# A change to a kernel

A Trainium2 kernel in Tile. Each change is traced through the code before it is run; then its result is given, and at the end why.

## The inputs

From the reference program:

~~~python
kernel_name = 'mk_rec_standalone_d1_rec_9f20fc'
def setup_inputs(seed: int = 0):
    np.random.seed(seed)
    _w = jnp.asarray
    def _rec_inputs():
        import jax
        import jax.numpy as jnp
        _rk = jax.random.key(seed)
        r_sparse_embedding = -9.29491e-06 + 0.100016 * jax.random.normal(jax.random.fold_in(_rk, 1), (1024, 39, 64), jnp.float32)
        return r_sparse_embedding
    r_sparse_embedding = _rec_inputs()
    def _L0_rec_setup():
        import jax, jax.numpy as jnp
        import numpy as np
        B, F, E = (2048, 39, 64)
        HID = [64, 64, 64]
        def _cin_layer(Xk, X0, W, b):
            O = W.shape[0]
            Hk, Fdim = (Xk.shape[1], X0.shape[1])
            Wr = W.reshape(O, Hk, Fdim)
            return jnp.einsum('bhe,bfe,ohf->boe', Xk, X0, Wr) + b[None, :, None]
        key = jax.random.key(seed)
        ks = jax.random.split(key, 10)
        x = jax.random.normal(ks[0], (B, F, E), dtype=jnp.float32) * 0.1
        in0, in12 = (F * F, F * HID[0])
        W0 = jax.random.normal(ks[1], (HID[0], in0), dtype=jnp.float32) * 0.02
        b0 = jnp.zeros((HID[0],), dtype=jnp.float32)
        W1 = jax.random.normal(ks[2], (HID[1], in12), dtype=jnp.float32) * 0.02
        b1 = jnp.zeros((HID[1],), dtype=jnp.float32)
        W2 = jax.random.normal(ks[3], (HID[2], in12), dtype=jnp.float32) * 0.02
        b2 = jnp.zeros((HID[2],), dtype=jnp.float32)
        fc_w = jax.random.normal(ks[4], (1, sum(HID)), dtype=jnp.float32) * 0.05
        fc_b = jnp.zeros((1,), dtype=jnp.float32)
        return {'sparse_embedding': x, 'W0': W0, 'b0': b0, 'W1': W1, 'b1': b1, 'W2': W2, 'b2': b2, 'fc_w': fc_w, 'fc_b': fc_b}
    _L0_rec_all = _L0_rec_setup()
    _L0_rec_in = {k: v for k, v in _L0_rec_all.items() if k in ('W0', 'b0', 'W1', 'b1', 'W2', 'b2', 'fc_w', 'fc_b', )}
    del _L0_rec_all
    return {
        "r_sparse_embedding": r_sparse_embedding,
        "L0_rec_W0": _L0_rec_in["W0"],
        "L0_rec_b0": _L0_rec_in["b0"],
        "L0_rec_W1": _L0_rec_in["W1"],
        "L0_rec_b1": _L0_rec_in["b1"],
        "L0_rec_W2": _L0_rec_in["W2"],
        "L0_rec_b2": _L0_rec_in["b2"],
        "L0_rec_fc_w": _L0_rec_in["fc_w"],
        "L0_rec_fc_b": _L0_rec_in["fc_b"],
    }
~~~

## The kernel

This version passes the check below.

~~~python
from contextlib import ExitStack
import concourse.bass as bass
import concourse.tile as tile
from concourse import mybir
from concourse._compat import with_exitstack
F32 = mybir.dt.float32
I32 = mybir.dt.int32
AF = mybir.ActivationFunctionType
ALU = mybir.AluOpType
AX = mybir.AxisListType
B, F, E, H = 1024, 39, 64, 64
FH = F * H
NG = 3
K = NG * F
STEP = (0, 15, 9, 6)
BASE = (0, 3, 5, 20)
LAST = 11
EXTRA = (None, 6, 17, 28)
NX = 11
HR = 64
PAIRS = ((0, 1), (0, 2), (0, 3), (1, 2), (2, 3), (1, 3))
NPAIR = len(PAIRS)
ORDER = (0, 1, 3, 2, 4, 5)
NCHUNK = NPAIR + 1
MM = 512
SUB = 1024
BLK = 2048
NA = 10
NQ = NA // 2
NW = 20
BB = BLK // E
SB = SUB // E
NBLK = B // BB
FT = F + 1
NTAB = 3
_dist = sorted(
    min(d % F, -d % F)
    for i, k in PAIRS
    for j in range(NG)
    for d in [(STEP[k] - STEP[i]) * j + BASE[k] - BASE[i]]
)
assert sorted(_dist + [LAST]) == list(range(1, F // 2 + 1))
assert max(2 * s + b for s, b in zip(STEP, BASE)) < F
assert K + NX == 128 and EXTRA[1:] == tuple(6 + LAST * i for i in range(3))
@with_exitstack
def cin_kernel(ctx: ExitStack, tc: tile.TileContext, x, w0t, b0, w1, b1, w2, b2, fc_w, fc_b, out):
    nc = tc.nc
    PSUM = bass.MemoryType.PSUM
    DRAM = bass.MemoryType.DRAM
    const = ctx.enter_context(tc.tile_pool(name="const", bufs=1))
    dram = ctx.enter_context(tc.tile_pool(name="dram", bufs=1, space=DRAM))
    prods = ctx.enter_context(tc.tile_pool(name="prods", bufs=4))
    psum = ctx.enter_context(tc.tile_pool(name="psum", bufs=8, space=PSUM))
    ctx.enter_context(tc.manual_schedule())
    xv = x.rearrange("b f e -> f b e")
    xd = [dram.tile([2 * FT, BLK], F32, name=f"xd{k}") for k in range(NTAB)]
    xh = [dram.tile([FT, SUB], F32, name=f"xh{k}") for k in range(2)]
    def bank(name):
        return psum.tile([128, MM], F32, name=name, tag="po")
    def load(n, engine=nc.sync):
        first = n % 2 * FT
        engine.dma_start(
            xd[n // 2 % NTAB][first : first + F].rearrange("f (b e) -> f b e", e=E),
            xv[:, n * BB : (n + 1) * BB, :],
        )
    def gather_rows(dst, table, k):
        nc.gpsimd.indirect_dma_start(
            dst, None, table, bass.IndirectOffsetOnAxis(ap=lists[:, k : k + 1], axis=0)
        )
    def roll(n):
        for i in range(4):
            k = n % 2 * 4 + i
            gather_rows(rt[n % 2][:, i], xd[n // 2 % NTAB][: FT if k < 4 else 2 * FT], k)
    def roll_half(n):
        for k, dst in enumerate((ut, vt)):
            gather_rows(dst[n // 2 % 2], xd[n // 2 % NTAB], 8 + k)
    wa = const.tile([128, NCHUNK, 2 * H], F32, name="wa")
    fc = const.tile([H, 2], F32, name="fc")
    v2 = const.tile([128, 2, H], F32, name="v2")
    bias = const.tile([H, 2], F32, name="bias")
    b0s = const.tile([H, 1], F32, name="b0s")
    fc0s = const.tile([128, 1], F32, name="fc0s")
    fcb = const.tile([1, 1], F32, name="fcb")
    wfin = const.tile([H + F, 1], F32, name="wfin")
    kfin = const.tile([1, 1], F32, name="kfin")
    lists = const.tile([128, 10], I32, name="lists")
    rt = [const.tile([128, 4, BLK], F32, name=f"r{k}") for k in range(2)]
    ut = [const.tile([128, BLK], F32, name=f"u{k}") for k in range(2)]
    vt = [const.tile([128, BLK], F32, name=f"v{k}") for k in range(2)]
    both = const.tile([128, F * FT], F32, name="both")
    pairs = const.tile([128, NCHUNK, 128], F32, name="pairs")
    unit = const.tile([128, 128], F32, name="unit")
    def product(n, c, cols=slice(0, BLK), p=None):
        if p is None:
            p = prods.tile([128, BLK], F32, name="p", tag="p")
        if c < NPAIR:
            i, k = PAIRS[c]
            r = rt[n % 2]
            nc.vector.tensor_tensor(p[:, cols], r[:, i, cols], r[:, k, cols], ALU.mult)
        else:
            nc.vector.tensor_tensor(p, ut[n // 2 % 2], vt[n // 2 % 2], ALU.mult)
        return p
    prep = tc.tile_pool(name="prep", bufs=1)
    with prep as prep:
        w2s = prep.tile([128, FH // 2], F32, name="w2s")
        w1s = prep.tile([128, FH // 2], F32, name="w1s")
        w0s = prep.tile([128, NW * H], F32, name="w0s")
        part = prep.tile([FT, 4 * NA, H], F32, name="part")
        fcrow = prep.tile([128, 3 * H], F32, name="fcrow")
        column = prep.tile([128, 2, 32], F32, name="column")
        fc2 = prep.tile([128, H], F32, name="fc2")
        ones = prep.tile([16, 2, 128], F32, name="ones")
        warm = prep.tile([1, 1], F32, name="warm")
        place = prep.tile([128, 1], I32, name="place")
        apart = prep.tile([128, 128], I32, name="apart")
        shifts = prep.tile([128, 3, 3], F32, name="shifts")
        parity = prep.tile([128, 1], I32, name="parity")
        mask = prep.tile([128, 2], F32, name="mask")
        nc.vector.memset(fcrow, 0.0)
        nc.vector.memset(ones, 1.0)
        nc.vector.memset(fc2, 0.0)
        nc.vector.memset(v2, 0.0)
        nc.vector.memset(warm, 0.0)
        w0v = w0t.rearrange("b a h -> b (a h)")
        layers = fc_w.rearrange("o (k h) -> h (o k)", h=H)
        nc.sync.dma_start(fcrow[0::32], fc_w.to_broadcast([4, 3 * H]))
        nc.scalar.dma_start(w2s, w2.rearrange("o (s n) -> (o s) n", s=2))
        def load_half(k):
            nc.scalar.dma_start(
                xh[k][0:F].rearrange("f (b e) -> b f e", e=E), x[k * SB : (k + 1) * SB]
            )
        load_half(0)
        for s, n in enumerate((NW, F - NW)):
            nc.scalar.dma_start(
                w0s[H * s : H * s + F, 0 : n * H], w0v[:, s * NW * H : (s * NW + n) * H]
            )
        for s in range(2):
            nc.scalar.dma_start(
                w1s[H * s : H * s + H], w1[:, s * FH // 2 : (s + 1) * FH // 2]
            )
        load_half(1)
        nc.gpsimd.iota(place, pattern=[[0, 1]], base=0, channel_multiplier=1)
        for i in range(3):
            for k, by in enumerate((STEP[i + 1], BASE[i + 1], EXTRA[i + 1] - K)):
                nc.gpsimd.memset(shifts[:, k, i : i + 1], float(by))
        for k in range(2):
            nc.gpsimd.dma_start(xh[k][F:FT].rearrange("r (p c) -> p r c", c=128), ones[0:8, 0:1])
        nc.gpsimd.iota(apart, pattern=[[1, 128]], base=0, channel_multiplier=-1)
        nc.scalar.copy(warm, warm)
        pv = [bank("pv") for _ in range(2)]
        pt = [bank("pt") for _ in range(2)] + pv
        idle = bank("idle")
        pw = [bank("pw") for _ in range(2)]
        def spin(n=1, cols=MM // 2):
            for _ in range(n):
                nc.tensor.matmul(
                    idle[:, 0:cols],
                    nc.const_aps.tensor(1.0, (128, 128), F32),
                    nc.const_aps.tensor(1.0, (128, cols), F32),
                    start=True,
                    stop=True,
                )
        spin(4)
        spin(1, MM // 4)
        tmp = prep.tile([128, 16], F32, name="tmp")
        wide = prep.tile([128, 5, 3], F32, name="wide")
        fields_of = prep.tile([128, 6], F32, name="fields_of")
        third = prep.tile([128, 1], I32, name="third")
        used = [0]
        def new():
            used[0] += 1
            return tmp[:, used[0] - 1 : used[0]]
        def step(x, at, by, out=None):
            out = new() if out is None else out
            nc.vector.tensor_scalar(out, x, at, by, ALU.is_ge, ALU.mult)
            return out
        def fused(out, x, scalar, y, op0, op1):
            nc.vector.scalar_tensor_tensor(out, x, scalar, y, op0, op1)
        row, f0, j, extra, t, half, q = new(), new(), new(), new(), new(), new(), new()
        field = [fields_of[:, i : i + 1] for i in range(6)]
        nc.vector.tensor_scalar(third, place, 171, None, ALU.mult)
        nc.vector.tensor_copy(row, place)
        nc.vector.tensor_scalar(parity, place, 1, None, ALU.bitwise_and)
        nc.vector.tensor_scalar(third, third, 9, None, ALU.logical_shift_right)
        for s in range(2):
            nc.vector.tensor_scalar(mask[:, s : s + 1], parity, s, None, ALU.is_equal)
        step(row, K, 1.0, extra)
        nc.vector.tensor_copy(f0, third)
        nc.vector.tensor_scalar(wide[:, 3], shifts[:, 2], row, None, ALU.add)
        fused(j, f0, -float(NG), row, ALU.mult, ALU.add)
        nc.vector.tensor_scalar(wide[:, 0], shifts[:, 1], f0, None, ALU.add)
        nc.vector.tensor_scalar(field[0], f0, float(F), None, ALU.min)
        for quad in range(4):
            rows = slice(32 * quad, 32 * quad + 32)
            at = 2 * H + 16 * quad
            nc.vector.transpose(
                column[rows, 0], fcrow[rows, at : at + 16].unsqueeze(2).to_broadcast([32, 16, 2])
            )
        nc.vector.tensor_scalar(fc2[:, 0::32], mask, column[:, 0, 0:1], None, ALU.mult)
        for quad in range(4):
            rows = slice(32 * quad, 32 * quad + 32)
            at = H + quad % 2 * 32
            nc.vector.transpose(column[rows, 1], fcrow[rows, at : at + 32])
        fused(wide[:, 1], shifts[:, 0], j, wide[:, 0], ALU.mult, ALU.add)
        step(wide[:, 1], F, -float(F), wide[:, 2])
        nc.vector.tensor_tensor(wide[:, 1], wide[:, 1], wide[:, 2], ALU.add)
        nc.vector.tensor_tensor(wide[:, 4], wide[:, 3], wide[:, 1], ALU.subtract)
        fused(fields_of[:, 1:4], wide[:, 4], extra, wide[:, 1], ALU.mult, ALU.add)
        nc.vector.tensor_copy(lists[:, 0:4], fields_of[:, 0:4])
        nc.vector.tensor_scalar(lists[:, 4:8], fields_of[:, 0:4], float(FT), None, ALU.add)
        nc.gpsimd.memset(pairs, 0.0)
        bothv = both.rearrange("p (a b) -> p a b", b=FT)
        nc.gpsimd.memset(bothv[0:H, :, F], 0.0)
        def load_ones(k):
            nc.gpsimd.dma_start(xd[k][F::FT].rearrange("r (p c) -> p r c", c=128), ones)
        load_ones(0)
        nc.vector.tensor_scalar(unit, apart, 0, None, ALU.is_equal)
        halves = [slice(0, SUB), slice(SUB, BLK)]
        for k, cols in enumerate(halves):
            for i in range(3):
                gather_rows(rt[0][:, i, cols], xh[k], i)
            if not k:
                load(1, nc.gpsimd)
        for k, cols in enumerate(halves):
            nc.sync.dma_start(xd[0][0:F, cols], xh[k][0:F])
        gather_rows(rt[0][:, 3], xd[0][:FT], 3)
        blocks = prep.tile([128, 2, 320], F32, name="blocks")
        w2v = w2s.rearrange("p (h f) -> p h f", f=F)
        for k in range(2):
            for u in range(4):
                f0 = u // 2 * 19 + k * 10
                nc.tensor.matmul(
                    pv[k][32 * u : 32 * u + 32, 0:320],
                    fc2[:, u % 2 * 32 : u % 2 * 32 + 32],
                    w2v[:, :, f0 : f0 + 10],
                    start=True,
                    stop=True,
                )
        for s in range(2):
            for k in range(NW // 2):
                n = min(128, (F - NW * s) * H - k * 128)
                nc.tensor.transpose(
                    pw[s][0:n, k * FT : k * FT + F],
                    w0s[H * s : H * s + F, k * 128 : k * 128 + n],
                    unit[H * s : H * s + F, H * s : H * s + F],
                )
        for k in range(2):
            nc.vector.transpose(
                blocks[:, k].rearrange("p (f h) -> p f h", h=32),
                pv[k][:, 0:320].rearrange("p (h f) -> p f h", f=10),
            )
        v2c = blocks.rearrange("h k (f j) -> h (k f) j", j=32)[:, :, 0]
        for s in range(2):
            rows = slice(H * s, H * s + H)
            nc.scalar.copy(v2[rows, s, F:FT], column[rows, 1, 0:1])
        for s in range(2):
            rows = slice(H * s, H * s + H)
            nc.vector.tensor_copy(v2[rows, s, 0:20], v2c[0:H])
            nc.scalar.copy(v2[rows, s, 20:F], v2c[H:128, 1:20])
        step(row, HR, 1.0, half)
        fused(q, half, -float(HR), row, ALU.mult, ALU.add)
        nc.vector.tensor_tensor(field[4], q, step(q, F, -float(F)), ALU.add)
        nc.vector.tensor_tensor(field[4], field[4], step(q, 56, 11.0), ALU.add)
        nc.vector.tensor_scalar(field[5], q, float(F), None, ALU.min)
        fused(t, q, -50.0, step(q, 45, 1.0), ALU.add, ALU.mult)
        for y in (t, step(q, 50, -float(F)), step(q, 56, -6.0)):
            nc.vector.tensor_tensor(field[5], field[5], y, ALU.add)
        nc.vector.tensor_scalar(half, half, float(FT), None, ALU.mult)
        nc.vector.tensor_scalar(lists[:, 8:10], fields_of[:, 4:6], half, None, ALU.add)
        roll_half(0)
        roll(1)
        nc.sync.dma_start(fc0s[H:128], layers[:, 0:1])
        nc.sync.dma_start(b0s, b0.rearrange("(h o) -> h o", o=1))
        for k, t in enumerate((b1, b2)):
            nc.sync.dma_start(bias[:, k : k + 1], t.rearrange("(h o) -> h o", o=1))
            nc.sync.dma_start(fc[:, k : k + 1], layers[:, k + 1 : k + 2])
        nc.sync.dma_start(fcb, fc_b.rearrange("(p o) -> p o", o=1))
        for k in (1, 2):
            load_ones(k)
        load(2, nc.gpsimd)
        load(3, nc.gpsimd)
        copies = (nc.vector.tensor_copy, nc.scalar.copy)
        for k, (a, n) in enumerate(((0, NW), (NW, F - NW))):
            for t in range(2):
                m = (n + 1 - t) // 2
                src = pw[k][H * t : H * t + H, 0 : m * FT].rearrange("h (a b) -> h a b", b=FT)
                copies[k](bothv[0:H, a + t : a + t + 2 * m - 1 : 2, 0:F], src[:, :, 0:F])
        spin()
        w1v = w1s.rearrange("o (h f) -> o h f", f=F)
        groups = [(k, min(NA * k, F - NA)) for k in range(4)]
        for k, a in groups:
            nc.tensor.matmul(
                pt[k][:, 0 : 32 * NA],
                v2.rearrange("o s b -> o (s b)"),
                w1v[:, :, a : a + NA],
                start=True,
                stop=True,
            )
        spin()
        for k, a in groups:
            slots = part[:, NA * k : NA * k + NA].rearrange("b (j t) h -> b t j h", t=2)
            for s in range(2):
                copies[k % 2](
                    slots[:, :, :, 32 * s : 32 * s + 32],
                    pt[k][H * s : H * s + FT, 0 : 32 * NA].rearrange(
                        "b (h t j) -> b t j h", t=2, h=32
                    ),
                )
        turns = pw + pt[0:2]
        for k, a in groups:
            for j in range(NQ):
                nc.tensor.transpose(
                    turns[k][:, j * FT : j * FT + FT],
                    part[:, NA * k + 2 * j : NA * k + 2 * j + 2].rearrange("b a h -> b (a h)"),
                    unit[0:FT, 0:FT],
                )
        for k, a in groups:
            for t in range(2):
                lo = max(NA * k, a + NQ * t)
                n = a + NQ * t + NQ - lo
                copies[k % 2](
                    both[H:128, lo * FT : (lo + n) * FT],
                    turns[k][H * t : H * t + H, (NQ - n) * FT : NQ * FT],
                )
        spin(2)
        first = [prods.tile([128, BLK], F32, name="p", tag="p") for _ in range(3)]
    def weight_rows(c):
        def put(at, by, n, a, b, sa, sb, twice=True):
            out = pairs[:, c, at : at + by * (n - 1) + 1 : by]
            def diagonal(p, q, sp, sq):
                at, by = p * FT + q, sp * FT + sq
                return both[:, at : at + by * (n - 1) + 1 : by]
            if twice:
                nc.vector.tensor_tensor(
                    out, diagonal(a, b, sa, sb), diagonal(b, a, sb, sa), ALU.add
                )
            else:
                nc.scalar.copy(out, diagonal(a, b, sa, sb))
        if c == NPAIR:
            put(0, 1, F, 0, 0, 1, 1, False)
            put(39, 1, 6, 0, F, 1, 0, False)
            put(45, 1, 5, 6, 34, 1, 1)
            put(50, 1, 6, 11, 0, 1, 1)
            put(56, 1, 6, 28, 0, 1, 1)
            nc.vector.tensor_copy(pairs[:, c, HR:], pairs[:, c, 0:HR])
            return
        i, k = PAIRS[c]
        if i == 0:
            put(K, 1, NX, EXTRA[k], F, 1, 0, False)
        elif k - i == 1:
            put(K, 1, NX, EXTRA[i], EXTRA[k], 1, 1)
        for j in range(NG):
            a, b = STEP[i] * j + BASE[i], STEP[k] * j + BASE[k]
            cuts = sorted({0, F - a, F - b, F})
            for lo, hi in zip(cuts, cuts[1:]):
                put(NG * lo + j, NG, hi - lo, (a + lo) % F, (b + lo) % F, 1, 1)
    turned = []
    def weight_turn(c):
        place = len(turned) % 4 * 128
        if not place:
            tr = bank("tr")
        else:
            tr = turned[-1]
        turned.append(tr)
        at = slice(place, place + 128)
        nc.tensor.transpose(tr[:, at], pairs[:, c], unit)
        nc.scalar.copy(wa[:, c], tr[:, at])
    work = ctx.enter_context(tc.tile_pool(name="work", bufs=2))
    sums = const.tile([H + F, B], F32, name="sums")
    po, g = {}, {}
    def multiply(n, c, p, quarters=range(BLK // MM)):
        half = c == NPAIR
        for k in (n, n + 1) if half else (n,):
            if k not in po:
                po[k] = [bank("po") for _ in range(BLK // MM)]
        for m in quarters:
            for h in range(2 if half else 1):
                w = slice(h * HR, (h + 1) * HR) if half else slice(0, 128)
                nc.tensor.matmul(
                    po[n + h][m],
                    wa[w, c, :],
                    p[w, bass.ts(m, MM)],
                    start=c == opens[n + h],
                    stop=c == closes[n + h],
                )
    def fields(n):
        g[n] = []
        h = n % 2 * HR
        for m in range(BLK // SUB):
            gt = work.tile([H + F, SUB], F32, name="g", tag="g")
            nc.scalar.copy(gt[H : H + F], ut[n // 2 % 2][h : h + F, bass.ts(m, SUB)])
            g[n].append(gt)
    def finish(n):
        z = [work.tile([H, SUB], F32, name="z", tag="z") for _ in range(BLK // SUB)]
        for m in range(BLK // MM):
            nc.scalar.activation(
                z[m // 2][:, bass.ts(m % 2, MM)], po[n][m][H:128], AF.Identity, bias=fc0s[H:128]
            )
        for m in range(BLK // MM):
            at = bass.ts(m % 2, MM)
            gt = g[n][m // 2]
            nc.vector.scalar_tensor_tensor(
                gt[0:H, at], po[n][m][0:H], b0s, z[m // 2][:, at], ALU.add, ALU.mult
            )
            if m % 2:
                b_at = n * BB + m // 2 * SB
                nc.vector.tensor_reduce(
                    sums[:, b_at : b_at + SB], gt.rearrange("p (b e) -> p b e", e=E), AX.X, ALU.add
                )
    def finish_quarter(n, m):
        t = work.tile([H, MM], F32, name="zq", tag="zq")
        at = bass.ts(m % 2, MM)
        gt = g[n][m // 2][:, at]
        nc.scalar.activation(t, po[n][m][H:128], AF.Identity, bias=fc0s[H:128])
        nc.vector.scalar_tensor_tensor(gt[0:H], po[n][m][0:H], b0s, t, ALU.add, ALU.mult)
        b_at = n * BB + m * MM // E
        nc.vector.tensor_reduce(
            sums[:, b_at : b_at + MM // E], gt.rearrange("p (b e) -> p b e", e=E), AX.X, ALU.add
        )
    def last_weights(pk):
        nc.tensor.matmul(pk[0:F, 0:1], v2[0:H, 0, 0:F], bias[:, 0:1], start=True, stop=True)
        nc.tensor.matmul(pk[0:1, 1:2], bias[:, 0:1], fc[:, 0:1], start=True, stop=False)
        nc.tensor.matmul(pk[0:1, 1:2], bias[:, 1:2], fc[:, 1:2], start=False, stop=True)
        nc.vector.memset(wfin[0:H], 1.0)
        nc.scalar.copy(wfin[H : H + F], pk[0:F, 0:1])
        nc.scalar.activation(kfin, pk[0:1, 1:2], AF.Identity, bias=fcb, scale=float(E))
    AHEAD = 4
    TAIL = 2
    steps = []
    for n in range(0, NBLK, 2):
        steps += [(n, c) for c in ORDER + (NPAIR,)] + [(n + 1, c) for c in ORDER]
    opens, closes, over = {}, {}, {}
    for at, (n, c) in enumerate(steps):
        for k in (n, n + 1) if c == NPAIR else (n,):
            opens.setdefault(k, c)
            closes[k] = c
            over[k] = at
    over = {at: k for k, at in over.items()}
    p = {}
    for k, (n, c) in enumerate(steps[:3]):
        p[n, c] = first[k]
        if k != 1:
            weight_rows(c)
        if not k:
            weight_turn(c)
            spin()
        if k < 2:
            for m in range(2):
                product(n, c, slice(m * MM, (m + 1) * MM), p[n, c])
                if not k and not m:
                    weight_rows(steps[1][1])
        else:
            product(n, c, halves[0], p[n, c])
    for n, c in steps[:3]:
        product(n, c, halves[1], p[n, c])
    n, c = steps[3]
    weight_rows(c)
    p[n, c] = product(n, c)
    for k, (n, c) in enumerate(steps[:3]):
        multiply(n, c, p[n, c], (0,))
        if k < 2:
            weight_turn(steps[k + 1][1])
        multiply(n, c, p[n, c], (1,))
    for at, (n, c) in enumerate(steps[:-TAIL]):
        if c == 0 and 2 <= n and n + 4 < NBLK:
            load(n + 4)
        quarters = range(BLK // MM)
        if at < 3:
            quarters = quarters[2:]
        if at < NPAIR and at > 1:
            multiply(n, c, p[n, c], quarters[:1])
            weight_turn(steps[at + 1][1])
            quarters = quarters[1:]
        multiply(n, c, p.pop((n, c)), quarters)
        if at == NPAIR - 1:
            fields(0)
        if at == NCHUNK + 2:
            last_weights(bank("pk"))
        if at - 1 in over:
            finish(over[at - 1])
            fields(over[at - 1] + 1)
        if at + AHEAD < len(steps):
            n, c = steps[at + AHEAD]
            if at + AHEAD <= NPAIR:
                weight_rows(c)
            p[n, c] = product(n, c)
            if c == ORDER[-1] and n + 2 < NBLK:
                roll(n + 2)
                if n % 2 == 0:
                    roll_half(n + 2)
                if n < 2:
                    load(n + 4, nc.gpsimd)
    for m in range(BLK // MM):
        for n, c in steps[-TAIL:]:
            multiply(n, c, p[n, c], (m,))
        finish_quarter(NBLK - 1, m)
    y = const.tile([1, B], F32, name="y")
    outv = out.rearrange("b o -> o b")
    done = B - MM // E
    for lo, hi in ((0, MM), (MM, done), (done, B)):
        py = bank("py")[0:1, 0 : hi - lo]
        nc.tensor.matmul(py, wfin, sums[:, lo:hi], start=True, stop=True)
        if hi < B:
            nc.scalar.activation(y[:, lo:hi], py, AF.Identity, bias=kfin)
        else:
            nc.vector.tensor_scalar(y[:, lo:hi], py, kfin, None, ALU.add)
    nc.scalar.dma_start(outv[:, 0:done], y[:, 0:done])
    nc.sync.dma_start(outv[:, done:B], y[:, done:B])
def kernel(
    r_sparse_embedding,
    L0_rec_W0,
    L0_rec_b0,
    L0_rec_W1,
    L0_rec_b1,
    L0_rec_W2,
    L0_rec_b2,
    L0_rec_fc_w,
    L0_rec_fc_b,
):
    import numpy as np
    import concourse.bacc as bacc
    from concourse.bass_utils import run_bass_kernel_spmd
    ins = {
        "x": r_sparse_embedding,
        "w0t": np.asarray(L0_rec_W0).reshape(H, F, F).transpose(2, 1, 0),
        "b0": L0_rec_b0,
        "w1": L0_rec_W1,
        "b1": L0_rec_b1,
        "w2": L0_rec_W2,
        "b2": L0_rec_b2,
        "fc_w": L0_rec_fc_w,
        "fc_b": L0_rec_fc_b,
    }
    nc = bacc.Bacc("TRN2", target_bir_lowering=False, num_devices=1)
    arrays, args = {}, []
    for name, a in ins.items():
        a = np.ascontiguousarray(a)
        arrays[f"in_{name}"] = a
        args.append(
            nc.dram_tensor(f"in_{name}", a.shape, mybir.dt.from_np(a.dtype), kind="ExternalInput").ap()
        )
    args.append(nc.dram_tensor("out_y", (B, 1), F32, kind="ExternalOutput").ap())
    with tile.TileContext(nc) as tc:
        cin_kernel(tc, *args)
    r = run_bass_kernel_spmd(nc, [arrays], core_ids=[0])
    return r.results[0]["out_y"]
~~~

## The check

Each version is built for the chip and then run in the instruction-level simulator with its race detector on. The run must end, and the outputs must be finite and agree with the reference within bounds. A version can fail by a data race, a semaphore race, a deadlock, NaN or inf, wrong values, a read of memory that it has not written, or a refusal by the build. The simulator fills memory that was never written with NaN and refuses most reads of bytes that still belong to an earlier tile. Tile gives a tile its slot at its first write; tiles of one tag take their slots in the order in which the code first writes them, while other ready work may be reordered; a deadlock over slots is found when the kernel is built.

## Change 1, to the kernel above

~~~diff
--- before.py
+++ after.py
@@ -106,51 +106,51 @@
         w1s = prep.tile([128, FH // 2], F32, name="w1s")
         w0s = prep.tile([128, NW * H], F32, name="w0s")
         part = prep.tile([FT, 4 * NA, H], F32, name="part")
-        fcrow = prep.tile([128, 3 * H], F32, name="fcrow")
-        column = prep.tile([128, 2, 32], F32, name="column")
+        fc12 = prep.tile([128, 2, H], F32, name="fc12")
+        spread = prep.tile([128, 2, 2, H], F32, name="spread")
         fc2 = prep.tile([128, H], F32, name="fc2")
         ones = prep.tile([16, 2, 128], F32, name="ones")
         warm = prep.tile([1, 1], F32, name="warm")
         place = prep.tile([128, 1], I32, name="place")
         apart = prep.tile([128, 128], I32, name="apart")
         shifts = prep.tile([128, 3, 3], F32, name="shifts")
-        parity = prep.tile([128, 1], I32, name="parity")
-        mask = prep.tile([128, 2], F32, name="mask")
-        nc.vector.memset(fcrow, 0.0)
         nc.vector.memset(ones, 1.0)
         nc.vector.memset(fc2, 0.0)
         nc.vector.memset(v2, 0.0)
         nc.vector.memset(warm, 0.0)
         w0v = w0t.rearrange("b a h -> b (a h)")
         layers = fc_w.rearrange("o (k h) -> h (o k)", h=H)
-        nc.sync.dma_start(fcrow[0::32], fc_w.to_broadcast([4, 3 * H]))
+        nc.sync.dma_start(
+            fc12.rearrange("p k h -> p (k h)"), fc_w[:, H : 3 * H].to_broadcast([128, 2 * H])
+        )
         nc.scalar.dma_start(w2s, w2.rearrange("o (s n) -> (o s) n", s=2))
         def load_half(k):
             nc.scalar.dma_start(
                 xh[k][0:F].rearrange("f (b e) -> b f e", e=E), x[k * SB : (k + 1) * SB]
             )
         load_half(0)
+        for s in range(2):
+            nc.scalar.dma_start(
+                w1s[H * s : H * s + H], w1[:, s * FH // 2 : (s + 1) * FH // 2]
+            )
         for s, n in enumerate((NW, F - NW)):
             nc.scalar.dma_start(
                 w0s[H * s : H * s + F, 0 : n * H], w0v[:, s * NW * H : (s * NW + n) * H]
             )
-        for s in range(2):
-            nc.scalar.dma_start(
-                w1s[H * s : H * s + H], w1[:, s * FH // 2 : (s + 1) * FH // 2]
-            )
         load_half(1)
         nc.gpsimd.iota(place, pattern=[[0, 1]], base=0, channel_multiplier=1)
+        nc.gpsimd.iota(apart, pattern=[[1, 128]], base=0, channel_multiplier=-1)
         for i in range(3):
             for k, by in enumerate((STEP[i + 1], BASE[i + 1], EXTRA[i + 1] - K)):
                 nc.gpsimd.memset(shifts[:, k, i : i + 1], float(by))
         for k in range(2):
             nc.gpsimd.dma_start(xh[k][F:FT].rearrange("r (p c) -> p r c", c=128), ones[0:8, 0:1])
-        nc.gpsimd.iota(apart, pattern=[[1, 128]], base=0, channel_multiplier=-1)
         nc.scalar.copy(warm, warm)
         pv = [bank("pv") for _ in range(2)]
         pt = [bank("pt") for _ in range(2)] + pv
         idle = bank("idle")
         pw = [bank("pw") for _ in range(2)]
+        pu = bank("pu")
         def spin(n=1, cols=MM // 2):
             for _ in range(n):
                 nc.tensor.matmul(
@@ -180,27 +180,23 @@
         field = [fields_of[:, i : i + 1] for i in range(6)]
         nc.vector.tensor_scalar(third, place, 171, None, ALU.mult)
         nc.vector.tensor_copy(row, place)
-        nc.vector.tensor_scalar(parity, place, 1, None, ALU.bitwise_and)
         nc.vector.tensor_scalar(third, third, 9, None, ALU.logical_shift_right)
-        for s in range(2):
-            nc.vector.tensor_scalar(mask[:, s : s + 1], parity, s, None, ALU.is_equal)
         step(row, K, 1.0, extra)
         nc.vector.tensor_copy(f0, third)
         nc.vector.tensor_scalar(wide[:, 3], shifts[:, 2], row, None, ALU.add)
         fused(j, f0, -float(NG), row, ALU.mult, ALU.add)
         nc.vector.tensor_scalar(wide[:, 0], shifts[:, 1], f0, None, ALU.add)
         nc.vector.tensor_scalar(field[0], f0, float(F), None, ALU.min)
-        for quad in range(4):
-            rows = slice(32 * quad, 32 * quad + 32)
-            at = 2 * H + 16 * quad
-            nc.vector.transpose(
-                column[rows, 0], fcrow[rows, at : at + 16].unsqueeze(2).to_broadcast([32, 16, 2])
-            )
-        nc.vector.tensor_scalar(fc2[:, 0::32], mask, column[:, 0, 0:1], None, ALU.mult)
-        for quad in range(4):
-            rows = slice(32 * quad, 32 * quad + 32)
-            at = H + quad % 2 * 32
-            nc.vector.transpose(column[rows, 1], fcrow[rows, at : at + 32])
+        def place_column(out, layer, view):
+            nc.vector.tensor_tensor(
+                spread[:, layer],
+                unit.rearrange(view, s=2),
+                fc12[:, layer].unsqueeze(1).to_broadcast([128, 2, H]),
+                ALU.mult,
+            )
+            nc.vector.tensor_reduce(out, spread[:, layer], AX.X, ALU.add)
+        nc.vector.tensor_scalar(unit, apart, 0, None, ALU.is_equal)
+        place_column(fc2[:, 0::32], 1, "p (h s) -> p s h")
         fused(wide[:, 1], shifts[:, 0], j, wide[:, 0], ALU.mult, ALU.add)
         step(wide[:, 1], F, -float(F), wide[:, 2])
         nc.vector.tensor_tensor(wide[:, 1], wide[:, 1], wide[:, 2], ALU.add)
@@ -214,7 +210,7 @@
         def load_ones(k):
             nc.gpsimd.dma_start(xd[k][F::FT].rearrange("r (p c) -> p r c", c=128), ones)
         load_ones(0)
-        nc.vector.tensor_scalar(unit, apart, 0, None, ALU.is_equal)
+        place_column(v2[:, :, F], 0, "p (s h) -> p s h")
         halves = [slice(0, SUB), slice(SUB, BLK)]
         for k, cols in enumerate(halves):
             for i in range(3):
@@ -236,23 +232,13 @@
                     start=True,
                     stop=True,
                 )
-        for s in range(2):
-            for k in range(NW // 2):
-                n = min(128, (F - NW * s) * H - k * 128)
-                nc.tensor.transpose(
-                    pw[s][0:n, k * FT : k * FT + F],
-                    w0s[H * s : H * s + F, k * 128 : k * 128 + n],
-                    unit[H * s : H * s + F, H * s : H * s + F],
-                )
+        spin(2)
         for k in range(2):
             nc.vector.transpose(
                 blocks[:, k].rearrange("p (f h) -> p f h", h=32),
                 pv[k][:, 0:320].rearrange("p (h f) -> p f h", f=10),
             )
         v2c = blocks.rearrange("h k (f j) -> h (k f) j", j=32)[:, :, 0]
-        for s in range(2):
-            rows = slice(H * s, H * s + H)
-            nc.scalar.copy(v2[rows, s, F:FT], column[rows, 1, 0:1])
         for s in range(2):
             rows = slice(H * s, H * s + H)
             nc.vector.tensor_copy(v2[rows, s, 0:20], v2c[0:H])
@@ -280,12 +266,6 @@
         load(2, nc.gpsimd)
         load(3, nc.gpsimd)
         copies = (nc.vector.tensor_copy, nc.scalar.copy)
-        for k, (a, n) in enumerate(((0, NW), (NW, F - NW))):
-            for t in range(2):
-                m = (n + 1 - t) // 2
-                src = pw[k][H * t : H * t + H, 0 : m * FT].rearrange("h (a b) -> h a b", b=FT)
-                copies[k](bothv[0:H, a + t : a + t + 2 * m - 1 : 2, 0:F], src[:, :, 0:F])
-        spin()
         w1v = w1s.rearrange("o (h f) -> o h f", f=F)
         groups = [(k, min(NA * k, F - NA)) for k in range(4)]
         for k, a in groups:
@@ -296,7 +276,6 @@
                 start=True,
                 stop=True,
             )
-        spin()
         for k, a in groups:
             slots = part[:, NA * k : NA * k + NA].rearrange("b (j t) h -> b t j h", t=2)
             for s in range(2):
@@ -306,14 +285,31 @@
                         "b (h t j) -> b t j h", t=2, h=32
                     ),
                 )
-        turns = pw + pt[0:2]
-        for k, a in groups:
+        turns = [pu] + pt[0:3]
+        def turn_fields(k):
             for j in range(NQ):
                 nc.tensor.transpose(
                     turns[k][:, j * FT : j * FT + FT],
                     part[:, NA * k + 2 * j : NA * k + 2 * j + 2].rearrange("b a h -> b (a h)"),
                     unit[0:FT, 0:FT],
                 )
+        turn_fields(0)
+        turn_fields(1)
+        for s in range(2):
+            for k in range(NW // 2):
+                n = min(128, (F - NW * s) * H - k * 128)
+                nc.tensor.transpose(
+                    pw[s][0:n, k * FT : k * FT + F],
+                    w0s[H * s : H * s + F, k * 128 : k * 128 + n],
+                    unit[H * s : H * s + F, H * s : H * s + F],
+                )
+        turn_fields(2)
+        turn_fields(3)
+        for k, (a, n) in enumerate(((0, NW), (NW, F - NW))):
+            for t in range(2):
+                m = (n + 1 - t) // 2
+                src = pw[k][H * t : H * t + H, 0 : m * FT].rearrange("h (a b) -> h a b", b=FT)
+                copies[k](bothv[0:H, a + t : a + t + 2 * m - 1 : 2, 0:F], src[:, :, 0:F])
         for k, a in groups:
             for t in range(2):
                 lo = max(NA * k, a + NQ * t)
~~~

### Trace

1. Hunks in diff order.
 - Tiles: `fcrow`, `column`, `parity` and `mask` go. `fc12` [128,2,64] and `spread` [128,2,2,64] come, both in `prep`.
 - Loads: `fc12` is filled by a broadcast DMA on sync. The two `w1s` DMAs go ahead of the `w0s` DMAs on scalar. The `apart` iota moves up on GpSimd.
 - PSUM: `pu = bank("pu")` is one more tile under tag `po` (8 slots).
 - Index section: the mask and transpose work is replaced by `place_column`. `unit` is built earlier, and `fc2[:, 0::32]` and `v2[:, :, F]` are reduce outputs.
 - Tensor queue: the `w0s` transposes move behind `turn_fields(1)`, `spin(2)` takes their old place, and two `spin()` calls go. `turns` becomes `[pu] + pt[0:3]`. The `bothv` copies move after all turns.

2. Names. The removed `parity`, `mask`, `fcrow` and `column` were read only by lines that are removed too: the `is_equal` lines that fill `mask`, the `fc2` scale, the quadrant transposes and the `v2[rows, s, F:FT]` scalar copies. The function `place_column` does not shadow the tile `place`. No dangling name remains.

3. `fc12`. `fc_w` is [1,192], and `fc_w[:, H : 3 * H]` is [1,128] broadcast to [128,128]. The destination view `p (k h)` is also [128,128]. Layer slot 0 holds columns 64..127 and slot 1 holds 128..191. Every byte of `fc12` is written before `place_column` reads it, through a traced dependency.

4. Is `fc2` still the same matrix? The old value at partition p, column 32s came from `column[:, 0, 0]`. For p = 32q+i it was `fc_w[128 + 16q + i//2]`, which is layer-2 weight p//2, kept where p%2 = s. The new view `"p (h s) -> p s h"` gives `unit[p, 2h+s]`, which is 1 only for h = p//2 and s = p%2.
 - p=0: s=0 gets weight 0, s=1 gets 0.
 - p=67: s=1, h=33 gets weight 33.
 - p=127: s=1 gets weight 63.
 The old quadrant 2, i=3 gives 32+1 = 33, which agrees. The slice `0::32` of 64 columns has 2 entries, matching the [128,2] result of reducing [128,2,64] over X.

5. Is `v2[:, :, F]` the same? The view `"p (s h) -> p s h"` gives `unit[p, 64s+h]`, so partition p gets layer-1 weight p%64 in plane s = p//64 and 0 in the other. The old copy used `at = H + quad % 2 * 32`. For p=100 (quad 3, i=4) that is weight 36, and 100-64 = 36. The other plane was zero by memset and is now written zero. Columns 0..38 are still written by the later copies, which do not touch column 39. The sums add one product to zeros, so the values are exact.

6. Order and legality of these instructions. `unit` is written by `tensor_scalar(unit, apart, 0, ...)` directly before the first `place_column`. The vector engine does both, and Tile adds the semaphore that the Trainium skill's Vector engine page says a same-engine read-after-write needs. Both SBUF inputs start at partition 0, so the two-quadrant hang does not arise. Shapes are [128,2,64] on all three operands, with a zero step only on an input. `spread` halves are separate per layer. `unit` is a const tile and is not overwritten later.
 `apart` is j-p, so `is_equal` 0 is the identity. Its iota on GpSimd waits on nothing from the vector engine, so no cycle forms with the `ones` DMAs behind it. `lists` is now computed after a wait on the `fc12` DMA; that DMA is first on sync and depends on nothing, so this is only a delay.

7. SBUF space. 1536 bytes per partition are added and about 1088 removed. The growth is small, and the total of const, `prods` and `prep` is near 185,000 bytes against about 212,992 usable. Closed.

8. `turns` aliasing. `pt` is `[pt0, pt1, pv0, pv1]`, so turns are pu, pt0, pt1, pv0. Does a turn overwrite a bank before its `part` copy? The copy loop for all four k is traced in full before `turn_fields(0)`.
 - k=0 writes `pu`, which nothing else has used.
 - k=1 writes pt0, read by the k=0 copy.
 - k=2 writes pt1, read by k=1.
 - k=3 writes pv0, read by k=2.
 Each is a tracked write-after-read. The input of turn k is `part` slots 10k..10k+9, written by group k. For k=3 a=29, and slots 30..39 hold fields 29..38 as before.
 Final reads take columns `(NQ - n) * FT : NQ * FT`. For k=3, t=0: lo=30, n=4, columns 40..200. All 200 columns are written by five 40-wide transposes over 128 rows. No unwritten read.

9. Moved `w0s` transposes. s=1, k=9 gives n = 1216-1152 = 64 rows; the reader for t=1 takes m=9 groups, so the missing rows 64..127 of group 9 are not read. The `bothv` copies are traced after the transposes. Column F of `bothv` comes from the earlier GpSimd memset. A bank shared by two engines? `copies[0]` reads pw0 and `copies[1]` reads pw1, and writes by the tensor engine into the same tile are serialized by Tile.

10. Queue cycles. Tensor order is: pv matmuls, spins, pt matmuls, turns 0 and 1, `w0s` transposes, turns 2 and 3. pt matmuls need `v2`, whose producers need only pv and `fc12`. Turn 0 needs vector copies of pt0 and turn 1 needs scalar copies of pt1. Both engines issue all their `part` copies before any `bothv` copy, so neither waits on a later tensor instruction. pt[2] reuses pv0 only after `blocks` is read. No cycle.

11. PSUM slots. First-write order is idle, pv0, pv1, pt0, pt1, pu, pw0, pw1: eight tiles on eight slots. The next is `tr`, the ninth. `idle` is still used afterwards by `spin()` following `weight_turn(c)`. Would `tr` need the slot of `idle`? Slots come from a free pool, not a fixed rotation. pv1 has its last read in the k=3 `part` copies, and pu, pt0, pt1, pv0, pw0 and pw1 in the copies to `both`, all before `tr`. So at least seven slots become free without `idle`.
 `po[0]` then needs four, and `tr` holds one. At step 6 `po[0]` and `po[1]` hold eight while both `tr` tiles are done, as before. A strict rotation would make `tr` wait for `idle` and lock up; this is the one residual doubt.

12. `spin(2)` and the removed spins write only `idle`, which nobody reads. The `w1s`/`w0s` swap leaves the destination ranges unchanged.

13. Weighing. The values of `fc2` and `v2` match, the aliased banks are drained before reuse, every read has a writer, and space holds. The riskiest new access is the first write of `tr` as the ninth PSUM tile while `idle` is live; it is closed by the last reads in `copies[k % 2](both[H:128, ...` before it, with slots taken from the free pool. A pass is the expected outcome.

Verdict before the run: it passes the check (chance of passing: 88 in 100).

### Result

The version passed the check.

## Why change 1 passed

A near version read memory that it had not written, or went out of bounds:

~~~text
RuntimeError: Attempt to read data for sbuf tensor fcrow_99 (id: 29) accessed memory that's partially uninitialized
~~~

From that version to this one (the hunks that bear on the fault; 9 others are left out):

~~~diff
--- before.py
+++ after.py
@@ -107,6 +107,6 @@
         w0s = prep.tile([128, NW * H], F32, name="w0s")
         part = prep.tile([FT, 4 * NA, H], F32, name="part")
-        fcrow = prep.tile([128, 3 * H], F32, name="fcrow")
-        column = prep.tile([128, 2, 32], F32, name="column")
+        fc12 = prep.tile([128, 2, H], F32, name="fc12")
+        spread = prep.tile([128, 2, 2, H], F32, name="spread")
         fc2 = prep.tile([128, H], F32, name="fc2")
         ones = prep.tile([16, 2, 128], F32, name="ones")
@@ -115,6 +115,4 @@
         apart = prep.tile([128, 128], I32, name="apart")
         shifts = prep.tile([128, 3, 3], F32, name="shifts")
-        parity = prep.tile([128, 1], I32, name="parity")
-        mask = prep.tile([128, 2], F32, name="mask")
         nc.vector.memset(ones, 1.0)
         nc.vector.memset(fc2, 0.0)
@@ -123,5 +121,7 @@
         w0v = w0t.rearrange("b a h -> b (a h)")
         layers = fc_w.rearrange("o (k h) -> h (o k)", h=H)
-        nc.sync.dma_start(fcrow[0::32], fc_w.to_broadcast([4, 3 * H]))
+        nc.sync.dma_start(
+            fc12.rearrange("p k h -> p (k h)"), fc_w[:, H : 3 * H].to_broadcast([128, 2 * H])
+        )
         nc.scalar.dma_start(w2s, w2.rearrange("o (s n) -> (o s) n", s=2))
         def load_half(k):
@@ -190,15 +188,14 @@
         nc.vector.tensor_scalar(wide[:, 0], shifts[:, 1], f0, None, ALU.add)
         nc.vector.tensor_scalar(field[0], f0, float(F), None, ALU.min)
-        for quad in range(4):
-            rows = slice(32 * quad, 32 * quad + 32)
-            at = 2 * H + 16 * quad
-            nc.vector.transpose(
-                column[rows, 0], fcrow[rows, at : at + 16].unsqueeze(2).to_broadcast([32, 16, 2])
-            )
-        nc.vector.tensor_scalar(fc2[:, 0::32], mask, column[:, 0, 0:1], None, ALU.mult)
-        for quad in range(4):
-            rows = slice(32 * quad, 32 * quad + 32)
-            at = H + quad % 2 * 32
-            nc.vector.transpose(column[rows, 1], fcrow[rows, at : at + 32])
+        def place_column(out, layer, view):
+            nc.vector.tensor_tensor(
+                spread[:, layer],
+                unit.rearrange(view, s=2),
+                fc12[:, layer].unsqueeze(1).to_broadcast([128, 2, H]),
+                ALU.mult,
+            )
+            nc.vector.tensor_reduce(out, spread[:, layer], AX.X, ALU.add)
+        nc.vector.tensor_scalar(unit, apart, 0, None, ALU.is_equal)
+        place_column(fc2[:, 0::32], 1, "p (h s) -> p s h")
         fused(wide[:, 1], shifts[:, 0], j, wide[:, 0], ALU.mult, ALU.add)
         step(wide[:, 1], F, -float(F), wide[:, 2])
@@ -214,5 +211,5 @@
             nc.gpsimd.dma_start(xd[k][F::FT].rearrange("r (p c) -> p r c", c=128), ones)
         load_ones(0)
-        nc.vector.tensor_scalar(unit, apart, 0, None, ALU.is_equal)
+        place_column(v2[:, :, F], 0, "p (s h) -> p s h")
         halves = [slice(0, SUB), slice(SUB, BLK)]
         for k, cols in enumerate(halves):
@@ -250,7 +240,4 @@
             )
         v2c = blocks.rearrange("h k (f j) -> h (k f) j", j=32)[:, :, 0]
-        for s in range(2):
-            rows = slice(H * s, H * s + H)
-            nc.scalar.copy(v2[rows, s, F:FT], column[rows, 1, 0:1])
         for s in range(2):
             rows = slice(H * s, H * s + H)
~~~

The easiest place to break was the layer-weight staging that feeds `fc2` and `v2[:, :, F]`. The near version wrote only four partitions with `nc.sync.dma_start(fcrow[0::32], ...)`. It lacked the `nc.vector.memset(fcrow, 0.0)` that stands in the passing kernel. Its `nc.vector.transpose` calls then read whole 32-row blocks, 31 rows of each unwritten. The message names `fcrow` as "partially uninitialized"; which transpose met it first is not printed, likely one filling `column[rows, 0]`.

The rule comes from the stated check and the message: a version can fail by a read of never-written bytes. By the code, only `column[:, 0, 0:1]` and `column[rows, 1, 0:1]` were used later, and those come from the written row. Harm on a chip is therefore unlikely, but not run.

This version needs no memset. `fc_w[:, H : 3 * H].to_broadcast([128, 2 * H])` fills all 128 partitions of `fc12`. `unit` is fully written before each `place_column`, and `tensor_tensor` fills the half of `spread` that `tensor_reduce` reads. One product per row survives, so `fc2` gets weight p//2 in the plane p%2, and `v2` gets weight p%64 in the plane p//64, as before.

The moved turns also hold: each of `[pu] + pt[0:3]` is unused or already copied into `part` before it is overwritten.

The trace in hindsight. The forecast was right. Step 3 decided it, with steps 4 to 6 for values and order and step 8 for the reused banks.

Two statements are false. Step 6, "`lists` is now computed after a wait on the `fc12` DMA": the passing kernel's transposes of `fcrow` already stood ahead of `lists` on the vector engine, so a wait on the sync weight DMA is not new. Step 10, "whose producers need only pv and `fc12`": `place_column` also reads `unit`, made from `apart`, and that adds no cycle.

Step 11 left open whether `tr`, the ninth PSUM tile, could take a slot other than that of `idle`. It rested on a guess about slot choice. The build passed, so no slot deadlock exists here.

To carry over. When a sparse load plus transposes is replaced by a broadcast load, a masked multiply and a reduce, check that every partition and column each instruction reads has been written, including values that are later discarded.
